# A change to a kernel

A Trainium2 kernel in raw Bass. Each change is traced through the code before it is run; then its result is given, and at the end why.

## The inputs

From the reference program:

~~~python
kernel_name = 'mk_seq_postln_d2_jaxref_r4_7ae0bc'
~~~

The reference program's inputs, by name, type and shape:

~~~text
L0_attn_x: float32 [2, 1024, 512]
L0_attn_cos: float32 [1024, 32]
L0_attn_sin: float32 [1024, 32]
L0_attn_Wq: float32 [512, 512]
L0_attn_Wk: float32 [512, 512]
L0_attn_Wv: float32 [512, 512]
L0_attn_Wo: float32 [512, 512]
L0_ffn_gate_up_packed: int32 [2816, 64]
L0_ffn_gate_up_scales: float16 [4, 2816]
L0_ffn_down_packed: int32 [512, 176]
L0_ffn_down_scales: float16 [11, 512]
L1_attn_Wq: float32 [32, 512]
L1_attn_Wk: float32 [32, 512]
L1_attn_Wog: float32 [512, 512]
L1_attn_Wig: float32 [512, 512]
L1_attn_Wo: float32 [512, 512]
L1_attn_g_norm_w: float32 [512]
L1_ffn_router_weight: float32 [512]
L1_ffn_router_bias: float32 [1]
L1_ffn_w1: float32 [512, 2048]
L1_ffn_b1: float32 [2048]
L1_ffn_w2: float32 [2048, 512]
L1_ffn_b2: float32 [512]
~~~

## The kernel

This version passes the check below. Parts that the changes do not touch are left out, as marked.

~~~python
from contextlib import ExitStack
import concourse.bass as bass
from concourse import mybir
F32 = mybir.dt.float32
F32R = mybir.dt.float32r
F16 = mybir.dt.float16
I32 = mybir.dt.int32
U16 = mybir.dt.uint16
ALU = mybir.AluOpType
ACT = mybir.ActivationFunctionType
AX = mybir.AxisListType
ds = bass.ds
P = 128
NB = 2
T = 1024
C = 512
KC = C // P
BLK = 512
TB = BLK // P
NBLK = NB * T // BLK
# ... lines 21 to 53 left out
class Constants:
    def __init__(self, nc, ctx):
        def sb(name, shape, dt=F32):
            return ctx.enter_context(nc.sbuf_tensor(name, shape, dt))
        self.ident = sb("ident", [P, P])
        self.ones = sb("ones", [P, P])
        self.before = sb("before", [P, P])
# ... lines 61 to 95 left out
class Carried:
    def __init__(self, nc, ctx):
        self.nc = nc
        size = 202 * 1024 + 64
        self.at = aligned(nc.sbuf_base)
        ctx.enter_context(nc.sbuf_tensor("arena", [P, size // 4], F32))
        self.ps = ctx.enter_context(nc.psum_tensor("ps", [P, 8, 512], F32))
        put = self.put
# ... lines 104 to 117 left out
    def put(self, name, shape, at, dt=F32):
        return self.nc.alloc_sbuf_tensor_at(name, shape, dt, offset=self.at + int(at * 1024))
def linear_attention(nc, x_in, xT, wT, gu_packed, gu_scales, dn_packed, dn_scales, dn_parts, carried, const):
    ctx, sems = ExitStack(), []
    ctx.callback(clear_semaphores, nc, sems)
    with ctx:
        def sb(name, shape, dt=F32):
            return ctx.enter_context(nc.sbuf_tensor(name, shape, dt))
        def sem(name):
            sems.append(nc.alloc_semaphore(name))
            return sems[-1]
        put = carried.put
# ... lines 130 to 170 left out
        ps = carried.ps
        KV, SMALL, PROJ, GROUP, ROWS_T = 0, 1, 4, 4, 0
# ... lines 173 to 249 left out
        def _(sp):
# ... lines 251 to 267 left out
            def rows_of(n, tiles, s):
                first, last = TB * n + tiles[0], TB * n + tiles[-1] + 1
# ... lines 270 to 312 left out
        def _(act):
            def x_high(n):
# ... lines 315 to 317 left out
                cols = slice(2 * P, BLK) if n == 0 else slice(0, BLK)
# ... lines 319 to 433 left out
        def _(dve):
# ... lines 435 to 440 left out
            def x_low(n):
                dve.wait_ge(s_xth, n + 1)
                cols = slice(2 * P, BLK) if n == 0 else slice(0, BLK)
# ... lines 444 to 641 left out
        def _(pe):
# ... lines 643 to 646 left out
            def tile_kv(b, n, weights=(WK, WV)):
                i = NT * b + n
                h, t = n // TB, n % TB
                bank = PROJ + 2 * (n % 2)
# ... lines 651 to 805 left out
class FinishRows:
    def __init__(self, nc, x, y, junk, const, sb, sem):
        self.x, self.y, self.junk, self.const = x, y, junk, const
        self.ss = sb("ss", [P, TB])
        self.ms = sb("fms", [P, TB])
# ... lines 811 to 817 left out
        self.s_ss = sem("squares_summed")
        self.s_ms = sem("mean_square_ready")
        self.s_rms = sem("rms_ready")
# ... lines 821 to 836 left out
    def mean_square(self, dve, b):
        dve.wait_ge(self.s_ss, TB * b + TB)
        dve.tensor_scalar(self.ms[:, :], self.ss[:, :], 1.0 / C, RMS_EPS, ALU.mult, ALU.add).then_inc(self.s_ms, 1)
    def inverse_rms(self, pool, b):
        pool.wait_ge(self.s_ms, b + 1)
        pool.tensor_tensor(self.rms[:, :], self.ms[:, :], self.const.minus_half[:, :], ALU.pow).then_inc(self.s_rms, 1)
# ... lines 843 to 878 left out
DK = 32
DOWN = 2
GLA_EPS = 1e-5
D_FF = 2048
FT = D_FF // P
TOP = T // 2
NT8 = T // P
def feed_forward_to_end(nc, carried, dn_packed, dn_parts, wqkT, wogT, wigT, woT, norm_w, router_w, router_b, x3, score,
# ... lines 887 to 889 left out
    with ctx:
        def sb(name, shape, dt=F32):
            return ctx.enter_context(nc.sbuf_tensor(name, shape, dt))
        def sem(name):
            sems.append(nc.alloc_semaphore(name))
            return sems[-1]
# ... lines 896 to 899 left out
        put = carried.put
        x, xt_hi, xt_lo = carried.x, carried.xt_hi, carried.xt_lo
        gu_val, dn_val, gu_scale, shift = carried.gu_val, carried.dn_val, carried.gu_scale, carried.shift
        HS = 3
# ... lines 904 to 920 left out
        o_hi = put("o_hi", [P, KC, BLK], 132, F32R)
        o_lo = put("o_lo", [P, KC, BLK], 140, F32R)
        o_f = put("o_f", [P, KC, BLK], 160)
        p_hi = put("p_hi", [P, KC, BLK], 168, F32R)
# ... lines 925 to 935 stand in the diff
        decay = put("decay", [P, 4, TB, DK], 196)
        qx, qs, kx, ks = (put(name, [P, TB, DK], 198 + i / 2) for i, name in enumerate(("qx", "qs", "kx", "ks")))
# ... lines 938 to 944 stand in the diff
        junk_own = put("junk_own", [P, P], 64)
        nw = sb("norm_w_sb", [P, KC])
        q_max = sb("q_max", [P, TB])
# ... lines 948 to 954 stand in the diff
        mv = sb("gmv", [P, TB, 2])
# ... lines 956 to 977 left out
        h_hi = [put(f"mh_hi{i}", [P, BLK], at_, F32R) for i, at_ in enumerate((188, 190, 102))]
        h_lo = [put(f"mh_lo{i}", [P, BLK], 194 + 2 * i, F32R) for i in range(HS)]
# ... lines 980 to 998 left out
        ps = carried.ps
        TOK, Y, F, AS, BC, OT = 3, 4, 5, 6, 6, 7
# ... lines 1001 to 1029 left out
        s_ftt = sem("features_transposed")
        s_pt = sem("pairs_taken")
        s_qt = sem("queries_taken")
        s_a = sem("scores_done")
        s_at = sem("scores_masked")
# ... lines 1035 to 1044 stand in the diff
        s_go = sem("go_done")
        s_sg = sem("gsilu_done")
        s_p = sem("p_ready")
        s_ph = sem("p_hi_done")
        s_pl = sem("p_lo_done")
        s_pll = sem("last_p_lo_done")
        s_y = sem("gy_done")
        s_ms = sem("gmean_square_ready")
        s_rms = sem("grms_ready")
# ... lines 1054 to 1106 left out
        m_hh = sem("mh_hi_done")
        m_hl = sem("mh_lo_done")
        m_y = sem("my_added")
# ... lines 1110 to 1126 left out
        rows = FinishRows(nc, x, y_sb, f_junk, const, sb, sem)
        block = ctx.enter_context(nc.Block())
        LAST = NBLK - 1
# ... lines 1130 to 1142 left out
        def tokens(n):
            if n == 0:
                return first_tokens[:, :, :]
            return ps[:, token_bank(n), :].rearrange("p (t f) -> p t f", t=TB)[:, :, 0:2 * DK]
        def gate_bank(n, m):
# ... lines 1148 to 1153 stand in the diff
            return 2 + t % 2 if n == LAST else Y
        def x_bank(k, c):
            return FG + c if k <= NBLK + 1 else F
        NPL = NB * NT8 // 2
# ... lines 1158 to 1246 left out
        def _(act):
# ... lines 1248 to 1277 left out
            def take_qk(n):
                act.wait_ge(s_qk, n + 1)
                act.wait_ge(s_sum, n)
                act.activation(qk_f[:, :], ps[:, qk_bank(n), :], ACT.Copy).then_inc(s_qkf, 1)
            def take_first_tokens():
                act.wait_ge(s_tok, 1)
                act.activation(first_tokens[:, :, :], ps[:, token_bank(0), :].rearrange("p (t f) -> p t f", t=TB)[:, :, 0:2 * DK],
                               ACT.Copy).then_inc(s_tkc, 1)
            def exponentials(n):
                act.wait_ge(s_qx, n + 1)
                act.activation(kx[:, :, :], tokens(n)[:, :, DK:2 * DK], ACT.Exp, scale=-1.0).then_inc(s_ke, 1)
                act.activation(qx[:, :, :], qx[:, :, :], ACT.Exp).then_inc(s_qe, 1)
            def softplus(n):
# ... lines 1291 to 1294 left out
                act.activation(soft[:, :, :, :], kx[:, :, :].unsqueeze(2).to_broadcast([P, TB, REP, DK]), ACT.Ln, bias=1.0).then_inc(s_sp, 1)
# ... lines 1296 to 1301 left out
            def take_pairs(n, t):
                i = TB * n + t
                act.wait_ge(s_ftt, i + 1)
                if n:
# ... lines 1306 to 1356 stand in the diff
                act.wait_ge(s_nw, 16)
                act.wait_ge(s_w[WO], 16)
                for c in chunks_of_c:
                    act.activation(w_hi[WO][:, c, :], w_raw[WO][:, c, :], ACT.Copy, scale=nw[:, c:c + 1]).then_inc(s_fold, 1)
            def p_high(n, m):
                act.wait_ge(s_p, KC * n + m + 1)
                act.wait_ge(s_y, TB * n)
                act.activation(p_hi[:, m, :], sg[m][:, :], ACT.Copy).then_inc(s_ph, 1)
            def upper_half(n):
                act.wait_ge(m_w[n % SLOTS], 16 * (n // SLOTS + 1))
                if n < 2:
                    act.wait_ge(s_go, KC * LAST)
                elif n < 8:
                    act.wait_ge(s_go, KC * NBLK)
# ... lines 1371 to 1379 left out
                act.activation(m_hi[n][:, :, :], raw(n), ACT.Copy).then_inc(m_wh, 1)
# ... lines 1381 to 1391 left out
            for b in range(NBLK):
                for j in range(IT):
# ... lines 1394 to 1415 left out
                    else:
                        act.activation(late_y[:, :], ps[:, LATE_Y, :], ACT.Copy).then_inc(s_ly, 1)
# ... lines 1418 to 1425 left out
                    elif 0 < b < LAST and j in (TAKE, TAKE + 1):
                        rows.squares(act, b - 1, range(2 * (j - TAKE), 2 * (j - TAKE) + 2))
# ... lines 1428 to 1433 left out
                x_high(NBLK + 1, c)
# ... lines 1435 to 1443 stand in the diff
                    if 0 < n < LAST:
# ... lines 1445 to 1449 left out
                    elif n == 0 and t == 1:
                        rows.squares(act, LAST, range(2, TB))
                    elif n == 0 and t == 2:
                        weight_high(WOG)
                    elif n == 0 and t == 3:
# ... lines 1455 to 1476 stand in the diff
                    softplus(n + 1)
# ... lines 1478 to 1488 left out
                p_high(n, 2)
# ... lines 1490 to 1495 stand in the diff
            upper_half(3)
            act.wait_ge(m_b1, 16)
            late = list(range(4, NCH))
            for b in range(NB):
                if b:
                    selected_high(b)
                for j in range(FT + 1):
                    if j < FT:
                        act.wait_ge(m_h1, FT * b + j + 1)
                        act.wait_ge(m_hl, FT * b + max(0, j - 1))
                        act.activation(h[j % 2][:, :], ps[:, H + j % 4, :], ACT.Gelu_apprx_tanh, bias=b1_sb[:, j:j + 1]).then_inc(m_g, 1)
                        act.wait_ge(m_g, FT * b + j + 1)
                        act.wait_ge(m_y, (FT - 1) * b + max(0, j - HS + 1))
                        if j == 0:
                            act.wait_ge(m_yt, TB * b)
                        act.activation(h_hi[j % HS][:, :], h[j % 2][:, :], ACT.Copy).then_inc(m_hh, 1)
# ... lines 1512 to 1529 left out
        def _(dve):
# ... lines 1531 to 1585 left out
            def q_shift(n):
                if n == 0:
                    dve.wait_ge(s_tkc, 1)
                else:
                    dve.wait_ge(s_tok, n + 1)
                dve.tensor_reduce(q_max[:, :], tokens(n)[:, :, 0:DK], AX.X, ALU.max).then_inc(s_qm, 1)
                dve.wait_ge(s_qm, n + 1)
                dve.tensor_tensor(qx[:, :, :], tokens(n)[:, :, 0:DK], q_max[:, :].unsqueeze(2).to_broadcast([P, TB, DK]),
                                  ALU.subtract).then_inc(s_qx, 1)
            def k_plus_one(n):
                dve.wait_ge(s_ke, n + 1)
                dve.tensor_scalar(kx[:, :, :], kx[:, :, :], 1.0, None, ALU.add).then_inc(s_k1, 1)
            def k_inverse(n):
                dve.wait_ge(s_k1, n + 1)
                dve.reciprocal(ks[:, :, :], kx[:, :, :]).then_inc(s_ks, 1)
            def k_sigmoid(n):
                k_plus_one(n)
                k_inverse(n)
# ... lines 1604 to 1628 left out
            def key_copies(n):
                dve.tensor_tensor(k_end[:, :, :], ks[:, :, :], decay[:, 3, :, :], ALU.mult).then_inc(s_ft, 1)
# ... lines 1631 to 1635 left out
            def mask(n, t):
                i = TB * n + t
# ... lines 1638 to 1645 stand in the diff
                dve.wait_ge(s_su, i + 1)
                dve.wait_ge(s_a, i + 1)
                dve.wait_ge(s_o, i)
                if n % 2 == 0 and t == 0:
                    dve.tensor_copy(state[t % 2][:, :], ps[:, AS, 0:P]).then_inc(s_s, 1)
                else:
                    dve.wait_ge(s_s, i)
                    dve.scalar_tensor_tensor(out=state[t % 2][:, :], in0=state[1 - t % 2][:, :], scalar=dec[:, t:t + 1],
                                             in1=ps[:, AS, 0:P], op0=ALU.mult, op1=ALU.add).then_inc(s_s, 1)
# ... lines 1655 to 1666 stand in the diff
                dve.wait_ge(s_of, TB * n + TB)
                dve.tensor_tensor(sg[m][:, :], sg[m][:, :], o_f[:, m, :], ALU.mult).then_inc(s_p, 1)
            def last_p_low(m):
                dve.wait_ge(s_ph, KC * LAST + m + 1)
                dve.tensor_tensor(p_lo[:, m, :], sg[m][:, :], p_hi[:, m, :].bitcast(F32), ALU.subtract).then_inc(s_pll, 1)
            def residual(n, t):
                i = TB * n + t
                if t == 0:
                    dve.wait_ge(s_rms, n + 1)
                dve.wait_ge(s_y, i + 1)
                dve.scalar_tensor_tensor(out=x[n][:, t, :], in0=ps[:, y_bank(n, t), :], scalar=rms[n % 2][:, t:t + 1], in1=x[n][:, t, :],
                                         op0=ALU.mult, op1=ALU.add).then_inc(s_r, 1)
# ... lines 1679 to 1681 left out
            def variance(n):
# ... lines 1683 to 1687 left out
                dve.tensor_scalar(var[:, :], mv[:, :, 1], LN_EPS, None, ALU.add).then_inc(s_var, 1)
# ... lines 1689 to 1720 left out
            def rank(b, t):
# ... lines 1722 to 1731 left out
                for a, (lo, hi, op) in enumerate(todo):
                    dve.tensor_scalar(junk[:, lo:hi], scores[b][:, lo:hi], s_t, None, op, ALU.add,
                                      accum_out=counts[:, len(todo) - 1 - a, t:t + 1]).then_inc(s_cnt, 1)
# ... lines 1735 to 1803 left out
            for b in range(NBLK):
                for j in range(IT):
# ... lines 1806 to 1842 left out
                    elif b == LAST and j == FRONT_SUMS + 1:
                        key_copies(0)
                        rows.mean_square(dve, b - 1)
# ... lines 1846 to 1848 left out
            for n in range(NBLK):
# ... lines 1850 to 1855 stand in the diff
                        for i in range(2 * (IT - ROWS_LAST), 3 * TB + 1):
                            rows.step(dve, LAST - 1, i)
                    if n == 0 and t == 3:
                        weight_low(WOG)
                    if n == 1:
# ... lines 1861 to 1868 stand in the diff
                        rank(0, 2 + t)
                if n == 1:
# ... lines 1871 to 1883 stand in the diff
                elif n:
# ... lines 1885 to 1890 left out
                if n == 2:
# ... lines 1892 to 1897 stand in the diff
                elif n == LAST:
# ... lines 1899 to 1937 left out
            for b in range(NB):
                first, behind = ((0, PLAIN_0), (PLAIN_0, NPL))[b]
                if b == 0:
                    selected_residual(b)
                for k in range(first, behind + 1):
                    if k < behind:
                        plain_statistics(k)
                    if k > first:
# ... lines 1946 to 1948 left out
                if b + 1 < NB:
# ... lines 1950 to 1955 stand in the diff
            normalise_selected(TB - 1)
        @block.gpsimd
        def _(pool):
            def join_o(n, t):
                i = TB * n + t
                pool.wait_ge(s_ol, i + 1)
# ... lines 1962 to 1967 stand in the diff
                    pool.wait_ge(s_r, TB * (n - 1))
                pool.tensor_tensor(rms[n % 2][:, :], ms[:, :], const.minus_half[:, :], ALU.pow).then_inc(s_rms, 1)
            def inverse_std(n):
                pool.wait_ge(s_var, n + 1)
                pool.tensor_tensor(rstd[:, :], var[:, :], const.minus_half[:, :], ALU.pow).then_inc(s_rstd, 1)
            def p_low(n, m):
                pool.wait_ge(s_ph, KC * n + m + 1)
                pool.tensor_tensor(p_lo[:, m, :], sg[m][:, :], p_hi[:, m, :].bitcast(F32), ALU.subtract).then_inc(s_pl, 1)
# ... lines 1976 to 1995 left out
            def between(b, j):
                if b == 0:
                    if j == ROUTE:
                        pool.wait_ge(s_row, 2 * NT8)
                    if ROUTE <= j < ROUTE + 4:
                        scatter_pairs(1, 2 * (j - ROUTE))
                        scatter_pairs(1, 2 * (j - ROUTE) + 1)
                    if j == ROUTE + 4:
                        load_selected(1)
                    if j == ROUTE + 5:
                        pool.wait_ge(s_pr, 16)
                    if ROUTE + 5 <= j < ROUTE + 7:
                        gather(1, 2 * (j - ROUTE - 5))
                        gather(1, 2 * (j - ROUTE - 5) + 1)
                    if j >= FT - PLAIN_0:
                        plain_rstd(j - FT + PLAIN_0)
                else:
                    if j == 2:
                        selected_rstd()
                    if PLAIN <= j < PLAIN + NPL - PLAIN_0:
                        plain_rstd(PLAIN_0 + j - PLAIN)
                    if j == STORE:
                        pool.wait_ge(m_out, TB)
                        plain_stored(pool, NPB)
                    if STORE <= j < STORE + TB:
                        store_selected(0, j - STORE)
# ... lines 2022 to 2026 left out
            def down_weights(j):
# ... lines 2028 to 2031 left out
                pool.tensor_tensor(dn_hi[:, j, :], dn_val[:, j % DN_SLOTS, :], scale_hi[i][:, :], ALU.mult).then_inc(s_dh, 1)
                pool.tensor_tensor(dn_lo[:, j, :], dn_val[:, j % DN_SLOTS, :], scale_lo[i][:, :], ALU.mult).then_inc(s_dl, 1)
            def product(k):
                pool.wait_ge(s_fsg, k + 1)
                pool.wait_ge(s_acc, 3 * (2 * k + 1) + 3)
                pool.tensor_tensor(f_sg[k % 2][:, :], f_sg[k % 2][:, :], acc[1][k % 2][:, :], ALU.mult).then_inc(s_h, 1)
            def f_low(k):
                pool.wait_ge(s_hh, k + 1)
                pool.wait_ge(s_dn, max(0, k - HS + 1))
                pool.tensor_tensor(f_lo[k % HS][:, :], f_sg[k % 2][:, :], f_hi[k % HS][:, :].bitcast(F32), ALU.subtract).then_inc(s_hl, 1)
            for b in range(NBLK):
                for j in range(IT):
# ... lines 2044 to 2046 left out
                    elif j == (ROWS_LAST if b == LAST else ROWS) - 1:
                        rows.inverse_rms(pool, b - 1)
                    f_low(IT * b + j)
                    if b == 0 and j == 5:
                        pool.wait_ge(s_late, 4)
# ... lines 2052 to 2057 stand in the diff
                    pool.wait_ge(s_id, 1)
                pool.wait_ge(s_row, NT8 * b + t + 1)
# ... lines 2060 to 2065 stand in the diff
                    if n == LAST and t == 0:
                        for u in range(3):
                            scatter(0, u)
                    elif n == LAST:
                        scatter(0, 2 + t)
                if n == 1:
# ... lines 2072 to 2082 stand in the diff
                    p_low(n, 3)
            pool.wait_ge(s_pr0, 16)
            for t in range(TB):
# ... lines 2086 to 2098 stand in the diff
                store_selected(1, t)
            pool.wait_ge(m_out, TB + 1)
# ... lines 2101 to 2103 left out
        def _(pe):
# ... lines 2105 to 2155 left out
            def transpose_x(k, c):
                if k == NBLK + 1:
                    bank_left(unit(NBLK, 0, 0), c)
                    pe.wait_ge(rows.s_out, TB * 2)
                elif k > NBLK:
                    i = TB * (k - NBLK - 1) + c
                    pe.wait_ge(s_pt, i + 1)
                    pe.wait_ge(s_qt, i + 1)
                    if c == 0:
                        pe.wait_ge(rows.s_out, TB * (k - NBLK + 1))
# ... lines 2166 to 2168 left out
            def project_qk(n):
                pe.wait_ge(s_xtl, KC * (NBLK + n))
                pe.wait_ge(s_qt, TB * n)
                pe.wait_ge(s_pt, TB * n)
                if n == 0:
                    pe.wait_ge(s_wl, 1)
                    bank_left(unit(LAST, FRONT_QK, 1), 0)
                for c in range(KC):
# ... lines 2177 to 2185 stand in the diff
                    ins = pe.transpose(ps[:, token_bank(n), t * P:(t + 1) * P], qk_f[:, t * P:(t + 1) * P], const.ident[:, :])
                ins.then_inc(s_tok, 1)
            def gate_sums(n):
# ... lines 2189 to 2192 left out
                for a, m in enumerate((const.within, const.to_half, const.upto, const.before)):
# ... lines 2194 to 2198 left out
            def transpose_features(n, t):
                i = TB * n + t
                pe.wait_ge(s_ft, n + 1)
                pe.wait_ge(s_pt, i)
                pe.wait_ge(s_qt, i)
                if 0 < n < LAST:
                    pe.wait_ge(s_xtl, KC * (NBLK + n) + t)
                if i == 0:
                    pe.wait_ge(s_acc, 3 * unit(NBLK, 0, 0))
                    pe.wait_ge(s_xtl, KC * (NBLK + 1))
                elif i == 1:
                    pe.wait_ge(rows.s_ye, TB * NBLK)
                F = feature_bank(n, t)
                pe.transpose(ps[0:2 * DK, F, 0:P], k_pair[:, t, :, :].rearrange("p a d -> p (a d)"), const.ident[:, :])
                pe.transpose(ps[0:2 * DK, F, P:2 * P], q_pair[:, t, :, :].rearrange("p a d -> p (a d)"), const.ident[:, :])
                pe.transpose(ps[:, F, 2 * P:3 * P], q_state[:, t, :, :].rearrange("p r d -> p (r d)"), const.ident[:, :]).then_inc(s_ftt, 1)
            def update(n, t):
# ... lines 2216 to 2218 left out
                if n == 1 and t == 0:
                    pe.wait_ge(s_sg, KC)
                if n == LAST and t == 0:
                    pe.wait_ge(s_sb, 1)
                for j in range(KC):
                    ins = pe.matmul(ps[j * DK:(j + 1) * DK, AS, 0:P], k_end[:, t, :], x[n][:, t, j * P:(j + 1) * P],
                                    start=True, stop=True, skip_group_check=True)
                ins.then_inc(s_su, 1)
            def scores(n, t):
                i = TB * n + t
# ... lines 2229 to 2240 stand in the diff
                if i == 0:
                    pe.wait_ge(rows.s_ye, TB * NBLK)
                elif t == 0:
                    pe.wait_ge(s_sg, KC * n)
# ... lines 2245 to 2268 stand in the diff
                    if m == 0:
                        pe.wait_ge(s_wl, 2)
                    if m < 3:
                        pe.wait_ge(rows.s_ye, TB * LAST + m + 1)
                    else:
                        pe.wait_ge(s_s, TB)
                        pe.wait_ge(s_at, TB)
                elif m == 0:
                    pe.wait_ge(s_r, TB * n)
# ... lines 2278 to 2284 stand in the diff
            def gate_o(n, m):
                if m == 0:
                    pe.wait_ge(s_ol, TB * n + TB)
                    pe.wait_ge(s_wl, 3)
                for c in range(KC):
                    ins = three_products(pe, ps[:, gate_bank(n, m), :], w_hi[WOG][:, c, m * P:(m + 1) * P], w_lo[WOG][:, c, m * P:(m + 1) * P],
                                         o_hi[:, c, :], o_lo[:, c, :], False, c == KC - 1)
                ins.then_inc(s_go, 1)
            def project_chunks(n, t, chunks_of_c):
                i = TB * n + t
                for c in chunks_of_c:
                    if t == 0:
                        if n < LAST:
                            pe.wait_ge(s_pl, KC * n + c + 1)
                        elif c < 2:
                            pe.wait_ge(s_pl, KC * LAST + c + 1)
                        else:
                            pe.wait_ge(s_pll, c - 1)
                    ins = three_products(pe, ps[:, y_bank(n, t), :], p_hi[:, c, t * P:(t + 1) * P], p_lo[:, c, t * P:(t + 1) * P],
                                         w_hi[WO][:, c, :], w_lo[WO][:, c, :], c == 0, c == KC - 1)
                if c == KC - 1:
                    ins.then_inc(s_y, 1)
            def out_bank_left(n, t):
                i = TB * n + t
                if n == 0 and t == 0:
                    pe.wait_ge(s_wl, 4)
                pe.wait_ge(s_r, max(i - 1, TB * n) if n == LAST else i)
# ... lines 2312 to 2327 stand in the diff
                    for t in range(TB):
                        ins = pe.transpose(ps[:, H + c, t * P:(t + 1) * P], xsel[b][:, t, c * P:(c + 1) * P], const.ident[:, :])
                    ins.then_inc(m_tp, 1)
            def up(b, j):
                if j < 4:
                    pe.wait_ge(m_xtl, KC * b + KC)
                else:
                    pe.wait_ge(m_g, FT * b + j - 3)
# ... lines 2336 to 2342 left out
            def down(b, j):
                pe.wait_ge(m_hh, FT * b + j + 1)
                pe.wait_ge(m_hl, FT * b + j + 1)
# ... lines 2346 to 2358 left out
                if j < FT - 1:
                    ins.then_inc(m_y, 1)
            def last_downs(t, tiles):
                for j in tiles:
                    pe.wait_ge(m_hh, FT + j + 1)
                    pe.wait_ge(m_hl, FT + j + 1)
                    n = chunks.index((W2, j // 2))
                    ins = three_products(pe, ps[:, MY + t, :], h_hi[j % HS][:, t * P:(t + 1) * P], h_lo[j % HS][:, t * P:(t + 1) * P],
                                         m_hi[n][:, j % 2, :], m_lo[n][:, j % 2, :], False, j == FT - 1)
                if j == FT - 1:
                    ins.then_inc(m_yt, 1)
# ... lines 2370 to 2377 stand in the diff
                    ins = pe.matmul(ps[:, bank + a, :], const.ones[:, :], diag[b][:, 4 * a:4 * a + 4, :].rearrange("p a n -> p (a n)"),
                                    start=True, stop=True)
                ins.then_inc(s_bc, 1)
            for b in range(NBLK):
                for j in range(IT):
# ... lines 2383 to 2387 left out
                    between = True
# ... lines 2389 to 2398 left out
                    else:
                        between = False
                    if between and k >= 2:
                        down_tiles(k - 2, range(2, 3))
                    project(b, j, 1)
                    if k >= 2:
                        down_tiles(k - 2, range(2 + between, TB))
            down_tiles(IT * NBLK - 2, range(TB))
            for c in range(KC):
                transpose_x(NBLK + 1, c)
# ... lines 2409 to 2443 stand in the diff
                    transpose_qk(n + 1)
# ... lines 2445 to 2450 stand in the diff
                if n:
                    gate_x(n, 2)
# ... lines 2453 to 2455 left out
                if n:
                    gate_x(n, 3)
# ... lines 2458 to 2490 left out
def transformer_two_layers(nc, x, xT, wqT, wkT, wvT, woT, gu_packed, gu_scales, dn_packed, dn_scales,
# ... lines 2492 to 2499 left out
    with ExitStack() as ctx:
        const = Constants(nc, ctx)
# ... lines 2502 to 2546 left out
~~~

## The check

Each version is built for the chip and then run in the instruction-level simulator with its race detector on. The run must end, and the outputs must be finite and agree with the reference within bounds. A version can fail by a data race, a semaphore race, a deadlock, NaN or inf, wrong values, a read of memory that it has not written, or a refusal by the build. The simulator fills memory that was never written with NaN and refuses most reads of bytes that still belong to an earlier tile.

## Change 1, to the kernel above

~~~diff
--- before.py
+++ after.py
@@ -925,11 +925,11 @@
         p_lo = put("p_lo", [P, KC, BLK], 176, F32R)
         q_state = put("q_state", [P, TB, REP, DK], 72)
         k_end = put("k_end", [P, TB, DK], 74)
-        pair_t = [put(f"pair_t{i}", [2 * DK, 2, P], 84 + i) for i in range(2)]
-        q_rows = [put(f"q_rows{i}", [P, P], 102 + i / 2) for i in range(2)]
-        at = [put(f"gat{i}", [P, P], 103 + i / 2) for i in range(2)]
+        pair_t = [put(f"pair_t{i}", [P, 2, P], 150 + i) for i in range(2)]
+        q_rows = [put(f"q_rows{i}", [P, P], 148 + i / 2) for i in range(2)]
+        at = [put(f"gat{i}", [P, P], 149 + i / 2) for i in range(2)]
         state = [put(f"state{i}", [P, P], 104 + i / 2) for i in range(2)]
-        o_tok = put("o_tok", [P, C], 184)
+        sq = [put(f"o_squares{i}", [P, KC, P], at_) for i, at_ in enumerate((184, 102))]
         qk_f = put("qk_f", [P, BLK], 194)
         first_tokens = put("first_tokens", [P, TB, 2 * DK], 192)
         soft = put("soft", [P, TB, REP, DK], 194)
@@ -938,7 +938,6 @@
         k_pair = put("k_pair", [P, TB, 2, DK], 200)
         q_pair = put("q_pair", [P, TB, 2, DK], 201)
         sg = [put(f"gsg{i}", [P, BLK], at_) for i, at_ in enumerate((186, 84, 102, 184))]
-        junk_a = sg[0]
         grow = kx
         router_junk = put("router_junk", [P, C], 156)
         rw_sb = put("rw_sb", [P, C], 192)
@@ -948,7 +947,6 @@
         q_sum = sb("q_sum", [P, TB])
         q_inv = sb("q_inv", [P, TB])
         dec = sb("dec", [P, TB])
-        ss = [sb(f"gss{i}", [P, TB]) for i in range(2)]
         ms = sb("ms", [P, TB])
         rms = [sb(f"grms{i}", [P, TB]) for i in range(2)]
         st = sb("gst", [P, TB, 6])
@@ -1035,10 +1033,12 @@
         s_su = sem("state_update_done")
         s_s = sem("state_ready")
         s_two = sem("two_chunks_done")
+        s_pz = sem("pair_rows_zeroed")
         s_o = sem("o_done")
-        s_ot = sem("o_taken")
+        s_osq = sem("o_squared")
+        s_osh = sem("o_squares_by_halves")
+        s_osc = sem("o_squares_over_chunks")
         s_ss = sem("o_squares_summed")
-        s_ott = sem("o_transposed")
         s_oh = sem("o_hi_done")
         s_ol = sem("o_lo_done")
         s_of = sem("o_joined")
@@ -1148,6 +1148,12 @@
             return (0, 1, 2, AS)[m] if n == 0 else (Y, 0, Y, 1)[m]
         def out_at(n, j):
             return (3 + j % 2, slice((j // 2) * P, (j // 2 + 1) * P)) if n == 0 else (j, slice(0, P))
+        def out_chunks(n):
+            if n == 0:
+                return ps[:, 3:5, 0:2 * P].rearrange("p a (h c) -> p h a c", c=P)
+            return ps[:, 0:4, 0:P]
+        def chunks_of_tile(n, tile):
+            return tile.rearrange("p (h a) c -> p h a c", a=2) if n == 0 else tile
         def feature_bank(n, t):
             return OT if n == 0 and t == 0 else F
         def y_bank(n, t):
@@ -1306,51 +1312,32 @@
                     act.wait_ge(s_pl, KC * n - 2)
                 if i >= 2:
                     act.wait_ge(s_o, i - 1)
-                act.activation(pair_t[t % 2][:, :, :].rearrange("d a n -> d (a n)"), ps[0:2 * DK, feature_bank(n, t), 0:2 * P], ACT.Copy).then_inc(s_pt, 1)
+                act.activation(pair_t[t % 2][0:2 * DK, :, :].rearrange("d a n -> d (a n)"), ps[0:2 * DK, feature_bank(n, t), 0:2 * P], ACT.Copy).then_inc(s_pt, 1)
             def take_queries(n, t):
                 i = TB * n + t
                 act.wait_ge(s_ftt, i + 1)
-                if n:
-                    act.wait_ge(s_pl, KC * n - 1)
                 if i >= 2:
                     act.wait_ge(s_o, i - 1)
                 act.activation(q_rows[t % 2][:, :], ps[:, feature_bank(n, t), 2 * P:3 * P], ACT.Copy).then_inc(s_qt, 1)
-            def take_o(n, t):
+            def o_high(n, t):
                 i = TB * n + t
                 act.wait_ge(s_o, i + 1)
-                act.wait_ge(s_ott, i)
-                act.wait_ge(s_ss, i)
-                act.wait_ge(s_pl, KC * n)
-                if n == 0:
-                    chunks_out, chunks_in = "p (h a c) -> p a h c", ps[:, 3:5, 0:2 * P].rearrange("p a (h c) -> p a h c", c=P)
-                    act.activation(o_tok[:, :].rearrange(chunks_out, a=2, c=P), chunks_in, ACT.Copy).then_inc(s_ot, 1)
-                else:
-                    act.activation(o_tok[:, :].rearrange("p (j c) -> p j c", c=P), ps[:, 0:4, 0:P], ACT.Copy).then_inc(s_ot, 1)
+                act.wait_ge(s_go, KC * n)
+                act.wait_ge(s_of, TB * n)
+                act.activation(chunks_of_tile(n, o_hi[:, :, t * P:(t + 1) * P]), out_chunks(n), ACT.Copy).then_inc(s_oh, 1)
             def square_o(n, t):
                 i = TB * n + t
-                act.wait_ge(s_ot, i + 1)
+                act.wait_ge(s_o, i + 1)
+                if i >= 2:
+                    act.wait_ge(s_ss, i - 1)
                 act.wait_ge(s_pl, KC * n)
-                if i == 0:
-                    act.wait_ge(rows.s_ss, TB * NBLK)
-                if n >= 2:
-                    act.wait_ge(s_rms, n - 1)
-                act.activation(junk_a[:, :], o_tok[:, :], ACT.Square, accum_out=ss[n % 2][:, t:t + 1]).then_inc(s_ss, 1)
-            def o_high(n, t):
-                i = TB * n + t
-                act.wait_ge(s_ott, i + 1)
-                act.wait_ge(s_go, KC * n)
-                act.wait_ge(s_of, TB * n)
-                act.activation(o_hi[:, :, t * P:(t + 1) * P], ps[:, OT, :].rearrange("p (m n) -> p m n", m=KC), ACT.Copy).then_inc(s_oh, 1)
+                act.activation(chunks_of_tile(n, sq[t % 2][:, :, :]), out_chunks(n), ACT.Square).then_inc(s_osq, 1)
             def silu(n, m):
                 k = KC * n + m
                 act.wait_ge(s_go, k + 1)
                 if m == 0:
                     act.wait_ge(s_pl, KC * n)
-                    act.wait_ge(s_ss, TB * n + TB)
-                elif m == 2:
-                    act.wait_ge(s_o, TB * n + TB)
-                elif m == 3:
-                    act.wait_ge(s_ott, TB * n + TB)
+                elif m >= 2:
                     act.wait_ge(s_ss, TB * n + TB)
                 act.activation(sg[m][:, :], ps[:, gate_bank(n, m), :], ACT.Silu).then_inc(s_sg, 1)
             def fold_norm_w(chunks_of_c):
@@ -1435,9 +1422,9 @@
             rows.take(act, LAST, 0, ps[:, FY, :], s_dn)
             for n in range(NBLK):
                 for t in range(TB):
-                    if n == 0 or t:
+                    if n == 0 and t == 0:
                         take_pairs(n, t)
-                    take_queries(n, t)
+                        take_queries(n, t)
                     if n == 0 and t == 0:
                         for u in range(1, TB):
                             rows.take(act, LAST, u, ps[:, FY + u, :], s_dn)
@@ -1455,22 +1442,17 @@
                         fold_norm_w(range(2))
                     if n == 0 and t == 0:
                         rows.squares(act, LAST, range(2))
-                    if t:
-                        square_o(n, t - 1)
                     if n == 0 and t == 3:
                         take_qk(1)
-                    if t:
-                        o_high(n, t - 1)
-                    take_o(n, t)
+                    if t < TB - 1:
+                        take_pairs(n, t + 1)
+                        take_queries(n, t + 1)
+                    o_high(n, t)
+                    square_o(n, t)
                 if n == 0:
                     exponentials(1)
-                    o_high(0, TB - 1)
                 elif n < LAST:
                     take_qk(n + 1)
-                    o_high(n, TB - 1)
-                else:
-                    o_high(n, TB - 1)
-                square_o(n, TB - 1)
                 if n < LAST:
                     if n:
                         exponentials(n + 1)
@@ -1490,6 +1472,7 @@
                 silu(n, 3)
                 if n < LAST:
                     take_pairs(n + 1, 0)
+                    take_queries(n + 1, 0)
                 p_high(n, 3)
             upper_half(2)
             selected_high(0)
@@ -1638,8 +1621,6 @@
                 dve.wait_ge(s_a, i + 1)
                 if i >= 2:
                     dve.wait_ge(s_o, i - 1)
-                if n:
-                    dve.wait_ge(s_pl, KC * n - 1)
                 dve.tensor_tensor(at[t % 2][:, :], ps[:, AS, P:2 * P], const.upto[:, :], ALU.mult).then_inc(s_at, 1)
             def next_state(n, t):
                 i = TB * n + t
@@ -1655,12 +1636,13 @@
             def o_low(n, t):
                 i = TB * n + t
                 dve.wait_ge(s_oh, i + 1)
-                dve.tensor_tensor(o_lo[:, :, t * P:(t + 1) * P], ps[:, OT, :].rearrange("p (m n) -> p m n", m=KC),
-                                  o_hi[:, :, t * P:(t + 1) * P].bitcast(F32), ALU.subtract).then_inc(s_ol, 1)
+                dve.wait_ge(s_osq, i + 1)
+                dve.tensor_tensor(chunks_of_tile(n, o_lo[:, :, t * P:(t + 1) * P]), out_chunks(n),
+                                  chunks_of_tile(n, o_hi[:, :, t * P:(t + 1) * P].bitcast(F32)), ALU.subtract).then_inc(s_ol, 1)
             def mean_square(n):
                 dve.wait_ge(s_ss, TB * n + TB)
                 dve.wait_ge(s_rms, n)
-                dve.tensor_scalar(ms[:, :], ss[n % 2][:, :], 1.0 / C, GLA_EPS, ALU.mult, ALU.add).then_inc(s_ms, 1)
+                dve.tensor_scalar(ms[:, :], ps[:, OT, 0:TB], 1.0 / C, GLA_EPS, ALU.mult, ALU.add).then_inc(s_ms, 1)
             def gated(n, m):
                 k = KC * n + m
                 dve.wait_ge(s_sg, k + 1)
@@ -1850,6 +1832,8 @@
                 for t in range(TB):
                     mask(n, t)
                     next_state(n, t)
+                    if t:
+                        o_low(n, t - 1)
                     if 0 < n < LAST:
                         x_low(NBLK + n + 1, t)
                     if n == 0 and t == 0:
@@ -1861,8 +1845,6 @@
                         rows.add_residual(dve, LAST, t)
                     if n:
                         residual(n - 1, t)
-                    if t:
-                        o_low(n, t - 1)
                     if n == 0 and t == 1:
                         rows.mean_square(dve, LAST)
                     if n == LAST:
@@ -1871,13 +1853,10 @@
                     rows.variance(dve, LAST)
                 if n:
                     variance(n - 1)
-                else:
-                    q_shift(1)
-                    k_plus_one(1)
                 o_low(n, TB - 1)
                 if n == 0:
-                    k_inverse(1)
-                mean_square(n)
+                    q_shift(1)
+                    k_sigmoid(1)
                 if n == LAST:
                     rank(0, 6)
                     rank(0, 7)
@@ -1892,6 +1871,7 @@
                     router(1)
                     diagonals(0)
                 gated(n, 0)
+                mean_square(n)
                 if n == 1:
                     for t in range(TB):
                         rows.normalise(dve, LAST, t)
@@ -1950,6 +1930,10 @@
                     selected_low(b + 1)
                     add_outputs(b)
                     layer_norm_block(dve, b, xsel[b], m_st, m_mv, m_var, m_rstd, m_filler, m_r, s_mst, m_ag, m_vr, m_rs, m_out)
+            dve.wait_ge(m_hh, FT * NB)
+            dve.wait_ge(m_hl, FT * NB - 1)
+            dve.wait_ge(m_y, (FT - 1) * (NB - 1) + FT - HS)
+            dve.tensor_tensor(h_lo[(FT - 1) % HS][:, :], h[(FT - 1) % 2][:, :], h_hi[(FT - 1) % HS][:, :].bitcast(F32), ALU.subtract).then_inc(m_hl, 1)
             for t in range(TB):
                 finish_selected(t)
             selected_inverse(TB - 1)
@@ -1962,6 +1946,13 @@
                 pool.wait_ge(s_p, KC * n)
                 tile = slice(t * P, (t + 1) * P)
                 pool.tensor_tensor(o_f[:, :, tile], o_hi[:, :, tile].bitcast(F32), o_lo[:, :, tile].bitcast(F32), ALU.add).then_inc(s_of, 1)
+            def sum_squares(n, t):
+                i = TB * n + t
+                q = sq[t % 2]
+                pool.wait_ge(s_osq, i + 1)
+                pool.tensor_tensor(q[:, 0:2, :], q[:, 0:2, :], q[:, 2:4, :], ALU.add).then_inc(s_osh, 1)
+                pool.wait_ge(s_osh, i + 1)
+                pool.tensor_tensor(q[:, 0, :], q[:, 0, :], q[:, 1, :], ALU.add).then_inc(s_osc, 1)
             def inverse_rms(n):
                 pool.wait_ge(s_ms, n + 1)
                 if n >= 2:
@@ -2052,6 +2043,9 @@
                         pool.tensor_tensor(carried.late_rstd[:, :], carried.late_var[:, :], const.minus_half[:, 0:1], ALU.pow).then_inc(s_lrstd, 1)
                     if b and j == (ROWS_LAST if b == LAST else ROWS) + TB - 1:
                         rows.inverse_std(pool, b - 1)
+            pool.wait_ge(s_ftt, 1)
+            for u in range(2):
+                pool.memset(pair_t[u][2 * DK:P, :, :], 0.0).then_inc(s_pz, 1)
             def scatter(b, t):
                 if t == 0:
                     pool.wait_ge(s_sig, b + 1)
@@ -2060,6 +2054,7 @@
                 scatter_pairs(b, t)
             for n in range(NBLK):
                 for t in range(TB):
+                    sum_squares(n, t)
                     join_o(n, t)
                     if n == 0 and t == 0:
                         rows.inverse_rms(pool, LAST)
@@ -2072,11 +2067,11 @@
                     rows.inverse_std(pool, LAST)
                 if n:
                     inverse_std(n - 1)
-                inverse_rms(n)
                 if n == LAST:
                     scatter(0, 6)
                     scatter(0, 7)
                 p_low(n, 0)
+                inverse_rms(n)
                 p_low(n, 1)
                 if n < LAST:
                     p_low(n, 2)
@@ -2086,13 +2081,14 @@
                 gather(0, t)
             inverse_std(LAST)
             for b in range(NB):
-                for j in range(FT):
+                for j in range(FT if b < NB - 1 else FT - 1):
                     pool.wait_ge(m_hh, FT * b + j + 1)
                     pool.wait_ge(m_y, (FT - 1) * b + max(0, j - HS + 1))
                     if j == 0:
                         pool.wait_ge(m_yt, TB * b)
                     pool.tensor_tensor(h_lo[j % HS][:, :], h[j % 2][:, :], h_hi[j % HS][:, :].bitcast(F32), ALU.subtract).then_inc(m_hl, 1)
                     between(b, j)
+            between(NB - 1, FT - 1)
             plain_stored(pool, NPL)
             for t in range(TB - 1):
                 pool.wait_ge(m_oa, t + 1)
@@ -2177,9 +2173,12 @@
                     ins = three_products(pe, ps[:, qk_bank(n), :], w_hi[WQK][:, c, :], w_lo[WQK][:, c, :], xt_hi[n % 2][:, c, :], xt_lo[n % 2][:, c, :],
                                          c == 0, c == KC - 1)
                 ins.then_inc(s_qk, 1)
+            def outputs_left(i):
+                pe.wait_ge(s_ol, i)
+                pe.wait_ge(s_osq, i)
             def transpose_qk(n):
                 pe.wait_ge(s_qkf, n + 1)
-                pe.wait_ge(s_ot, TB * n)
+                outputs_left(TB * n)
                 if n == 0:
                     bank_left(unit(LAST, FRONT_TOK, 1), 1)
                 for t in range(TB):
@@ -2229,12 +2228,14 @@
                 pe.wait_ge(s_pt, i + 1)
                 pe.wait_ge(s_at, i)
                 pe.wait_ge(s_dec, n + 1)
+                if i < 2:
+                    pe.wait_ge(s_pz, i + 1)
                 pe.matmul(ps[:, AS, P:2 * P], pair_t[t % 2][:, 0, :], pair_t[t % 2][:, 1, :], start=True, stop=True).then_inc(s_a, 1)
             def outputs(n, t):
                 i = TB * n + t
                 first = n % 2 == 0 and t == 0
                 pe.wait_ge(s_at, i + 1)
-                pe.wait_ge(s_ot, i)
+                outputs_left(i)
                 if not first:
                     pe.wait_ge(s_qt, i + 1)
                     pe.wait_ge(s_s, i)
@@ -2245,24 +2246,22 @@
                 for chunks_of_o in ((0, 1), (2, 3)) if n == 0 else (range(KC),):
                     for j in chunks_of_o:
                         bank, cols = out_at(n, j)
-                        ins = pe.matmul(ps[:, bank, cols], at[t % 2][:, :], x[n][:, t, j * P:(j + 1) * P], start=True, stop=first)
+                        ins = pe.matmul(ps[:, bank, cols], x[n][:, t, j * P:(j + 1) * P], at[t % 2][:, :], start=True, stop=first)
                     if not first:
                         if n == 0 and 2 in chunks_of_o:
                             pe.wait_ge(s_two, t)
                         for j in chunks_of_o:
                             bank, cols = out_at(n, j)
                             d = slice(j * DK, (j + 1) * DK)
-                            ins = pe.matmul(ps[:, bank, cols], q_rows[t % 2][d, :], state[1 - t % 2][d, :], start=False, stop=True)
+                            ins = pe.matmul(ps[:, bank, cols], state[1 - t % 2][d, :], q_rows[t % 2][d, :], start=False, stop=True)
                         if n == 0 and 0 in chunks_of_o:
                             ins.then_inc(s_two, 1)
                 ins.then_inc(s_o, 1)
-            def transpose_o(n, t):
+            def total_squares(n, t):
                 i = TB * n + t
-                pe.wait_ge(s_ot, i + 1)
-                pe.wait_ge(s_ol, i)
-                for m in range(KC):
-                    ins = pe.transpose(ps[:, OT, m * P:(m + 1) * P], o_tok[:, m * P:(m + 1) * P], const.ident[:, :])
-                ins.then_inc(s_ott, 1)
+                pe.wait_ge(s_osc, i + 1)
+                pe.wait_ge(s_ms, n)
+                pe.matmul(ps[:, OT, t:t + 1], sq[t % 2][:, 0, :], const.ones[:, 0:1], start=True, stop=True).then_inc(s_ss, 1)
             def gate_x(n, m, chunks_of_c=range(KC)):
                 k = KC * n + m
                 if n == 0:
@@ -2278,7 +2277,7 @@
                 elif m == 2:
                     pe.wait_ge(s_sg, k - 1)
                 else:
-                    pe.wait_ge(s_ot, TB * n + TB)
+                    outputs_left(TB * n + TB)
                 for c in chunks_of_c:
                     three_products(pe, ps[:, gate_bank(n, m), :], w_hi[WIG][:, c, m * P:(m + 1) * P], w_lo[WIG][:, c, m * P:(m + 1) * P],
                                    xt_hi[n % 2][:, c, :], xt_lo[n % 2][:, c, :], c == 0, False)
@@ -2312,16 +2311,16 @@
                 if t == 0 and n < LAST:
                     pe.wait_ge(s_sg, KC * n + 3)
                 elif t == 0:
-                    pe.wait_ge(s_ot, TB * NBLK)
+                    outputs_left(TB * NBLK)
             def project_out(n, t):
                 out_bank_left(n, t)
                 project_chunks(n, t, range(KC))
             def selected_transposes(b):
                 pe.wait_ge(s_sel, 16 * TB * (b + 1))
                 if b == 0:
-                    pe.wait_ge(s_ol, TB * NBLK)
-                    pe.wait_ge(s_ot, TB * NBLK)
+                    outputs_left(TB * NBLK)
                     pe.wait_ge(s_s, TB * NBLK)
+                    pe.wait_ge(s_ms, NBLK)
                 for c in range(KC):
                     if b:
                         pe.wait_ge(m_g, FT * b - KC + c + 1)
@@ -2370,8 +2369,8 @@
             def broadcast_scores(b, bank):
                 pe.wait_ge(s_diag, b + 1)
                 if b == 0:
-                    pe.wait_ge(s_ot, TB * LAST)
-                    pe.wait_ge(s_ol, TB * LAST)
+                    outputs_left(TB * LAST)
+                    pe.wait_ge(s_ms, LAST)
                 else:
                     pe.wait_ge(s_r, TB * NBLK)
                 for a in range(2):
@@ -2409,35 +2408,38 @@
             last_hidden_tile(IT * NBLK - 1)
             for n in range(NBLK):
                 for t in range(TB):
-                    transpose_features(n, t)
-                    early = 2 if n == 1 and t == 0 else 0
-                    if early:
-                        out_bank_left(0, 0)
-                        pe.wait_ge(s_sg, 3)
-                        project_chunks(0, 0, range(early))
+                    if t == 0:
+                        transpose_features(n, 0)
+                    early = 2 if t == 0 else 0
+                    if early and n:
+                        out_bank_left(n - 1, 0)
+                        project_chunks(n - 1, 0, range(early))
                     update(n, t)
+                    if early and n == 0:
+                        gate_x(0, 0, range(early))
                     scores(n, t)
                     if 0 < n < LAST:
                         transpose_x(NBLK + n + 1, t)
-                    if early:
-                        project_chunks(0, 0, range(early, KC))
+                    if early and n:
+                        project_chunks(n - 1, 0, range(early, KC))
                     elif n:
                         project_out(n - 1, t)
                     elif t < 3:
-                        gate_x(0, t)
+                        gate_x(0, t, range(early, KC))
                     else:
                         project_qk(1)
                     if t:
-                        transpose_o(n, t - 1)
+                        total_squares(n, t - 1)
+                    if t < TB - 1:
+                        transpose_features(n, t + 1)
                     outputs(n, t)
                 if n == 0:
+                    gate_x(0, 3, range(2))
                     transpose_qk(1)
-                    gate_x(0, 3, range(2))
                 elif n < LAST:
                     project_qk(n + 1)
                 if n:
                     gate_x(n, 0)
-                transpose_o(n, TB - 1)
                 if n == 0:
                     gate_x(0, 3, range(2, KC))
                 elif n < LAST:
@@ -2445,6 +2447,7 @@
                 if n:
                     gate_x(n, 1)
                 gate_o(n, 0)
+                total_squares(n, TB - 1)
                 gate_o(n, 1)
                 if n < LAST:
                     gate_sums(n + 1)
~~~

### Trace

1. Hunks in order.
- Buffers: `pair_t` becomes [P,2,P] at 150 and 151 KiB, `q_rows` at 148/148.5, `at` at 149/149.5. `o_tok`, `ss` and `junk_a` go. `sq` [P,KC,P] is added at 184 and 102 KiB.
- Semaphores: `s_pz`, `s_osq`, `s_osh`, `s_osc` are added; `s_ot` and `s_ott` go.
- `out_chunks` gives views of banks 3:5 (n=0) or 0:4, and `chunks_of_tile` the matching view of an SBUF tile.
- ACT: `o_high` and `square_o` read those banks; `silu` waits change; the takes move one tile ahead.
- DVE: `o_low` reads those banks, `mean_square` reads bank OT=7 and moves after `gated(n, 0)`, and the last `h_lo` subtract is added.
- Pool: `sum_squares`, the `pair_t` memsets, `inverse_rms` after `p_low(n, 0)`, a shorter last loop.
- PE: `outputs_left`, swapped matmul operands, `total_squares` into bank 7, a reordered loop.

2. Layout. `sq` is 512 fp32 = 2 KiB per partition: 184–186 and 102–104, the places of `sg[3]` and `sg[2]`. `state` starts at 104. `o_lo` spans 140–148, the moved buffers 148–152, `router_junk` starts at 156. The other tenants of 148–152 stand in left-out lines. No printed buffer overlaps there.

3. Values. The swapped matmul gives `x_chunk.T @ at`, which is [feature, token], the transpose that `transpose_o` used to produce. The state term has `state[d,:]` as lhsT, also [feature, token]. For n=0, chunk j sits in bank 3 + j%2, column block j//2. `out_chunks` orders (h, a) and `"p (h a) c"` gives chunk 2h+a = j, so they agree. `total_squares` contracts 128 feature partitions against `ones[:, 0:1]`, giving one sum per token in column t. Its `start=True` clears bits and keeps data, so columns 0..3 survive. Rows 64..127 of both score operands are zero, leaving the scores unchanged.

4. Memsets. Pool waits `s_ftt >= 1`, then makes two increments of `s_pz`; `scores` at i=0 waits 1 and at i=1 waits 2. `take_pairs` writes only partitions 0..63, disjoint from the memset's 64..127. The Trainium skill, "GPSIMD Engine Reference", warns that consecutive Pool instructions are no barrier between cores. Both memsets use the same cores 4–7, each working in program order, so value 1 belongs to the first. Whether `s_ftt >= 1` covers the earlier tenant of 150–152 is decided in left-out lines.

5. Output banks. `o_high` and `square_o` are both on ACT after `s_o >= i+1`. `o_low` waits `s_oh` and `s_osq` at i+1, so DVE reads after both. `outputs(i)` waits `s_ol >= i` and `s_osq >= i` before rewriting. `gate_x` (for n > 0, at m = 1 and m = 3), `transpose_qk` and `out_bank_left` use the same pair of waits, each stronger than the old `s_ot`.

6. Is `sq` reused safely? `square_o(i)` waits `s_ss >= i-1`, the matmul of tile i-2 on the same slot, itself behind `s_osc`. In `sum_squares` the second add waits `s_osh`. Against `sg`: `square_o` waits `s_pl >= KC*n`, and `silu` for m>=2 waits `s_ss >= TB*n+TB`. For i=0 and 1 the earlier tenants of 184 and 102 were written under the same `s_o` wait before (`take_o`) or earlier (`q_rows`). The dropped `rows.s_ss` wait guarded `junk_a`, which is gone.

7. Deadlock, tile loop. PE at t: `total_squares(i-1)` needs Pool's `sum_squares(i-1)`, which follows `join_o(i-2)` needing `s_ol >= i-1`; DVE issues `o_low(i-2)` at t-1 after `next_state`. `transpose_features(t+1)` waits `s_pt`, `s_qt >= i+1`, taken on ACT in the previous trip. For n=1 it also waits `s_xtl >= 4*5 + t+1`; `x_low(6, t)` supplies 20+t+1 in DVE's trip t, after `transpose_x(6, t)`, already issued. `outputs(i)` needs `o_low(i-1)`, which DVE now issues before `x_low`. `rows.s_ye >= 16` at i=1 depends on ACT's takes issued before `take_pairs(0,1)`. No cycle appears.

8. Deadlock, block end. PE runs `gate_o(n,0)`, then `total_squares(n,3)` waiting `s_osc >= 4n+4` and `s_ms >= n`. DVE: `o_low(n,3)`, `gated(n,0)` needing `silu(n,0)` and `s_of`, then `mean_square(n)`. Pool: `join_o(n,3)`, `p_low(n,0)`, `inverse_rms(n)`. `p_low(n,0)` needs `p_high(n,0)` and so `gated(n,0)`, which precedes `mean_square`. For n=0, `q_shift(1)` needs `transpose_qk(1)`, which waits `s_ol >= 4`; `o_low(0,3)` now comes first on DVE. `k_sigmoid(1)` waits for `exponentials(1)`, which follows `q_shift`. The chains resolve.

9. Bank 7. `total_squares(0,0)` follows `scores(0,0)` (`s_pt >= 1`) and `transpose_features(0,1)` (`s_qt >= 1`), so tile 0's features have left the bank. `total_squares` waits `s_ms >= n`, after the previous `mean_square` read. `broadcast_scores(0, ...)` uses two banks; with BC=6 these are 6 and 7, and it waits `s_ms >= 3`. Its readers must finish before `total_squares(3,0)`: `update(LAST,0)` waits `s_sb >= 1` earlier on PE. The call site and the increment of `s_sb` are left out. `selected_transposes(0)` waits `s_ms >= 4`, covering the last read.

10. Removed waits. `s_pl >= KC*n-1` in `take_queries` and `mask` guarded `sg[2]` at 102, which those buffers have left. `silu` m=0 lost `s_ss`, which guarded `junk_a`. `take_queries(n+1,0)` waits `s_o >= i-1`, long met. The removed `pe.wait_ge(s_sg, 3)` is repeated in `out_bank_left(0,0)` as `s_sg >= KC*n+3`. The early `project_chunks(n-1, 0, range(2))` writes bank Y=4 with `start` on c=0; `update`, `scores` and `transpose_x` write banks 6 and F in between, so the group's bits stay. The early `gate_x(0,0,range(2))` in bank 0 behaves the same way, and `gate_o` closes the group later as before.

11. The last `h_lo`. FT=16, j=15, b=1. DVE waits `m_hh >= 32`, `m_hl >= 31`, `m_y >= 15+13 = 28`; Pool's formula gave 15 + (15-3+1) = 28, so they match. Pool supplies 16+15 = 31 increments, and DVE's 32nd follows them, so every `m_hl` value has one source. Pool also waited `m_yt >= 4` at j=0, implied through `m_hl >= 31`. The slot `h_lo[0]` was written at j=12, within those 31. `last_downs` waits `m_hl >= 32`; `finish_selected` comes after the new line on DVE. Both operands start at partition 0. `between(1,15)` still runs once.

12. Legality. `o_low` has one PSUM input and `mean_square` one. Pool touches only SBUF. The n=0 views have three free dims, as the old `take_o` view had. The one-column matmul takes fp32 operands with a [128,1] output at bank offset 4t bytes, which is aligned. One semaphore is added net.

13. Weighing. No printed line yields a certain fault. The possible ones are a race at 148–152 KiB with a tenant in left-out lines, and bank 7 against the broadcast. The riskiest new access is Pool's memset of `pair_t[u][2*DK:P]`, closed by `pool.wait_ge(s_ftt, 1)` before it and `pe.wait_ge(s_pz, i + 1)` after it. The version is expected to pass, with a data race as the likeliest alternative.

Verdict before the run: it passes the check (chance of passing: 62 in 100).

### Result

The version failed with a data race.

~~~text
RaceCondition: Serialization hazard (Pool instruction with Q7 core 0 writing SBUF partitions 64-79 then Pool instruction with Q7 core 4 writing SBUF partitions 64-79): the earlier instruction is Pool instruction #177 and engine Pool is only synchronized with Pool instructions through #176 when the current instruction issues; two Q7 cores both reading, or both writing, the same 16 SBUF partitions at the same time can corrupt data and hang the Pool engine (seen on trn2 hardware). Make the Pool engine wait for the earlier instruction's completion before it issues the current one.
Earlier instruction:
I-6852 :  PL Memset out=[dt.float32@pair_t1_2939_set+16384:[[256, 64], [1, 256]]] mode=Const constant=0  update:S[pair_rows_zeroed]++1
Current instruction:
I-6854 :  PL TensorTensor wait:S[o_squared]>=1 out=[dt.float32@o_squares0_2946_set:[[512, 128], [1, 256]]] in=[dt.float32@o_squares0_2946_set:[[512, 128], [1, 256]], dt.float32@o_squares0_2946_set+256:[[512, 128], [1, 256]]] op=AluOpType.add  update:S[o_squares_by_halves]++1
~~~

## Trying a fix

The message names memset I-6852 (Pool #177, `pair_t1`) and add I-6854 in `sum_squares(0, 0)`. The memset starts at partition 64, and cores are counted from the operand's start, so core 0 writes 64-79; the add starts at 0, so core 4 writes 64-79. The add waits only for `s_osq`. That chain passes `scores(0, 0)`, which waits for `s_pz >= 1`, the first memset, likely #176; nothing waits for the second. The new `pool.memset(pair_t[u][2 * DK:P, :, :], 0.0)` set this off, and step 4's cores 4-7 are wrong. Pool must see both memsets complete before any full-height instruction. One wait after their loop covers all later ones. Before them stands `s_ftt >= 1`, and no complaint arose there; no other printed Pool compute instruction starts off partition 0.

~~~diff
--- before.py
+++ after.py
@@ -2047,4 +2047,5 @@
             for u in range(2):
                 pool.memset(pair_t[u][2 * DK:P, :, :], 0.0).then_inc(s_pz, 1)
+            pool.wait_ge(s_pz, 2)
             def scatter(b, t):
                 if t == 0:
~~~

The wait holds `sum_squares(0, 0)` until both increments of `s_pz` have come, so no core still writes 64-127 under another core's share. Both increments come from Pool instructions ahead of the wait, which need only `s_ftt >= 1`, so no cycle arises. No buffer or semaphore is added. The remaining risk is a fault after this early stop: the second slots at 148.5 and 149.5 KiB, or bank 7 against the broadcast, both resting on left-out lines. Chance of passing: 82 in 100.

The patched version passed the check.

The run confirms that Pool's own wait for `s_pz >= 2` removes the reported hazard, and no other fault showed; the patched version was not run on a chip. The patch cures the fault, keeps all of the change, and gives up only an overlap of the second memset with the Pool work after it. In the try, "nothing waits for the second" is false as written: `scores(0, 1)` does, but only after `outputs(0, 0)`.

## Why change 1 failed

The deciding rule comes from the message: two Q7 cores must not both read, or both write, the same 16 partitions at once, even where the bytes are disjoint, so Pool must first wait for the earlier instruction. Before the change no printed Pool compute instruction started off partition 0, so among those each core kept to its own 16 partitions. The message reports corruption and hangs on trn2; the chip case is not run.

The trace in hindsight. Step 4 went wrong: "Both memsets use the same cores 4–7, each working in program order". It took the core map of start partition 0 for an instruction starting at partition 64. Among Pool instructions, the step compared the memsets only with each other, never with the next one.

Of the waits inside `sum_squares`, step 6 checked only the second add's `s_osh` wait. Step 13 named the memset as riskiest, then closed it with `pool.wait_ge(s_ftt, 1)`, which comes before the memsets, and `pe.wait_ge(s_pz, i + 1)`, a wait on PE.

Seeing a fault there also needed the message's rule, since the bytes are disjoint. Step 13's other suspicions, 148–152 KiB and bank 7, stand unchanged in the patched version and were not reported.

Step 12's "One semaphore is added net" is false: four are added and two removed, so two.

To carry over. When a Pool compute instruction is added whose operand starts at another partition than those of the Pool instructions around it, the same 16 partitions can fall to different cores. Where two such instructions both read, or both write, those partitions, even in different buffers, check that Pool is ordered after the completion of the earlier before it issues the later, on both sides of the added one. A wait by another engine counts only if the chain back to Pool leaves Pool synchronized through the last such instruction.
